# A change to a kernel

A Trainium2 kernel in raw Bass. Each change is traced through the code before it is run; then its result is given, and at the end why.

## The inputs

From the reference program:

~~~python
kernel_name = 'mk_seq_preln_d1_jaxref_r8_59a183'
~~~

The reference program's inputs, by name, type and shape:

~~~text
L0_attn_x: float32 [8, 512, 128]
L0_attn_qkv_w: float32 [128, 16, 192]
L0_attn_qkv_b: float32 [16, 192]
L0_attn_out_w: float32 [16, 64, 128]
L0_attn_out_b: float32 [128]
L0_ffn_Wqkv: float32 [6, 128, 3072]
L0_ffn_q_scale: float32 [6, 64]
L0_ffn_k_scale: float32 [6, 64]
L0_ffn_Wo: float32 [6, 1024, 128]
L0_ffn_ln_g: float32 [6, 128]
L0_ffn_ln_b: float32 [6, 128]
L0_ffn_W1: float32 [6, 128, 682]
L0_ffn_b1: float32 [6, 682]
L0_ffn_W2: float32 [6, 341, 128]
L0_ffn_b2: float32 [6, 128]
~~~

## The kernel

This version passes the check below. Parts that the changes do not touch are left out, as marked.

~~~python
from contextlib import ExitStack
import numpy as np
import concourse.bass as bass
from concourse import mybir
ALU = mybir.AluOpType
ACT = mybir.ActivationFunctionType
AX_X = mybir.AxisListType.X
F32 = mybir.dt.float32
BF16 = mybir.dt.bfloat16
P = 128
BATCH, SEQ, E = 8, 512, 128
HEADS, D = 16, 64
INNER = HEADS * D
PAIRS = HEADS // 2
QTILES = SEQ // P
DEPTH = 6
WINDOW = 32
DIM_INNER = int(E * 4 * 2 / 3)
HCH = -(-DIM_INNER // P)
HROWS = [min(P, DIM_INNER - P * i) for i in range(HCH)]
# ... lines 21 to 26 left out
KT_STEP = P - WINDOW
KTILES = (SEQ - P) // KT_STEP + 1
GROUPS = HEADS // 4
STEPS = GROUPS * KTILES
QK_CHUNKS = 4
QK_PER_ITEM = QTILES * QK_CHUNKS
# ... lines 33 to 38 stand in the diff
    inv_freq = f(1.0) / f(10000.0) ** (half / f(D))
    t = np.arange(SEQ, dtype=f)
    freqs = t[:, None] * inv_freq[None, :]
    base_scale = (half + f(0.4 * D)) / f(1.4 * D)
    power = (t - SEQ // 2) / f(WINDOW // 2)
    scale = base_scale[None, :] ** power[:, None]
# ... lines 45 to 56 left out
def build(nc, T, out, depth=DEPTH):
    ITEMS = depth * BATCH
    with ExitStack() as ctx:
# ... lines 60 to 68 left out
        w_out = sb("w_out", [P, PAIRS, E])
        w1 = sb("w1", [P, 2 * DIM_INNER])
        w2 = sb("w2", [P, HCH, E])
        qT = sb("qT", [P, PAIRS, SEQ])
        kT = sb("kT", [P, PAIRS, SEQ])
        V = sb("V", [P, KTILES, INNER])
        attnT = sb("attnT", [P, PAIRS, SEQ])
        qkn = sb("qkn", [P, 2, 2 * INNER])
# ... lines 77 to 83 left out
        hidden = sb("hidden", [P, HCH, SEQ])
# ... lines 85 to 91 left out
        identf = sb("identf", [P, P])
# ... lines 93 to 103 left out
        b1 = sb("b1", [P, 2, HCH, DEPTH])
        b2 = sb("b2", [P, DEPTH])
        xs = sb("xs", [P, SEQ])
        xin = sb("xin", [P, SEQ])
        xn = sb("xn", [P, SEQ])
        rstd = sb("rstd", [P, SEQ])
        n2 = sb("n2", [P, 2, 2 * HEADS])
        rn = sb("rn", [P, 2, 2 * HEADS])
        nm = sb("nm", [P, 4 * STEPS])
        rs = sb("rs", [P, 4 * STEPS])
        ri = sb("ri", [P, 4 * STEPS])
        x_tok = sb("x_tok", [P, QTILES, E])
        pj = [psum(f"pj{i}") for i in range(2)]
        pt = psum("pt")
# ... lines 118 to 128 stand in the diff
        S = {k: sem(k) for k in names}
        block = ctx.enter_context(nc.Block())
        def first(n):
            return isinstance(n, int) and n == 0
        def second(n):
            return isinstance(n, int) and n == 1
        def at(n, i):
            return (n, i) if i >= 0 else (n - 1, i + STEPS)
        @block.sync
        def _(sp):
            with nc.allow_non_contiguous_dma(reason="small vectors, once"):
                sp.dma_start(x_tok[:], T["x"][0].rearrange("(t p) e -> p t e", p=P)).then_inc(S["x_in"], 16)
                c = S["const_in"]
                sp.dma_start(identf[:], T["ident"]).then_inc(c, 16)
                sp.dma_start(mask_f, T["masks"]).then_inc(c, 16)
                for j in range(3):
                    sp.dma_start(w_qkv[:, 0, j * INNER:(j + 1) * INNER].rearrange("e (h d) -> e h d", d=D),
                                 T["a_qkv_w"][:, :, j * D:(j + 1) * D]).then_inc(S["wa_in"], 16)
                sp.dma_start(w_out[:], T["a_out_w"].rearrange("(c two) d e -> (two d) c e", two=2)).then_inc(S["wa_in"], 16)
                qkv_b = T["a_qkv_b"].rearrange("(c two) (j d) -> j two d c", two=2, j=3)
                for j, dst in enumerate((bq, bk, bv)):
                    for two in range(2):
                        sp.dma_start(dst[two * D:(two + 1) * D, :], qkv_b[j, two]).then_inc(c, 16)
# ... lines 152 to 160 left out
                for ag in range(2):
                    for i in range(HCH):
                        lo = ag * DIM_INNER + i * P
# ... lines 164 to 204 left out
        def _(pe):
            def mean(bank, k):
                pe.wait_ge(S["ln_src"], k + 1)
                pe.matmul(bank[:], mean_w[:], xin[:], start=True, stop=True).then_inc(S["ln_mean"], 1)
            def variance(bank, k):
                pe.wait_ge(S["ln_squared"], k + 1)
                pe.matmul(bank[:], mean_w[:], rstd[:], start=True, stop=True).then_inc(S["ln_var"], 1)
# ... lines 212 to 214 left out
            with pe.Fori(0, BATCH) as b:
# ... lines 216 to 222 left out
                def project_qk(c):
                    if c == 1:
                        pe.wait_ge(S["av_out"], b * (2 * QTILES) + 2 * QTILES)
                    elif c >= 2:
                        pe.wait_ge(S["aq_out"], b * PAIRS + c)
                    pe.matmul(pj[0][:], w_qkv[:, 0, c * P:(c + 1) * P], xn[:], start=True, stop=True).then_inc(S["aq_mm"], 1)
                    if c >= 2:
                        pe.wait_ge(S["ak_out"], b * PAIRS + c)
                    pe.matmul(pj[1][:], w_qkv[:, 0, INNER + c * P:INNER + (c + 1) * P], xn[:], start=True, stop=True).then_inc(S["ak_mm"], 1)
                def project_v(t, g):
                    if t == 0:
                        pe.wait_ge(S["aq_out"] if g == 0 else S["ak_out"], b * PAIRS + 1)
                    else:
                        pe.wait_ge(S["av_out"], b * (2 * QTILES) + 2 * t + g - 1)
                    lo = 2 * INNER + g * 512
                    pe.matmul(pj[g][:], xn[:, t * P:(t + 1) * P], w_qkv[:, 0, lo:lo + 512], start=True, stop=True).then_inc(S["av_mm"], 1)
# ... lines 239 to 249 left out
                def turn(s):
                    qt = s % QTILES
                    pe.wait_ge(S["a_norm"], b * A_STEPS + s + 1)
                    if s >= 2:
                        pe.wait_ge(S["a_pt_odd"] if s % 2 else S["a_pt_even"], b * (A_STEPS // 2) + s // 2)
                    for kt in range(qt + 1):
                        m = pe.transpose(pturn[s % 2][:, kt * P:(kt + 1) * P], prob[:, s % 4, kt * P:(kt + 1) * P], identf[:])
                    m.then_inc(S["a_turned"], 1)
                def weigh(h):
# ... lines 259 to 281 left out
                pe.wait_ge(S["a_o_out"], b * PAIRS + PAIRS)
                for c in range(PAIRS):
                    m = pe.matmul(pj[0][:], w_out[:, c], attnT[:, c], start=(c == 0), stop=(c == PAIRS - 1))
                m.then_inc(S["a_wo"], 1)
                mean(pj[1], b * 2 + 1)
                variance(pj[0], b * 2 + 1)
            def project_qk(n, t, c):
# ... lines 289 to 330 stand in the diff
                    pe.wait_ge(S["tqk_out"], n * QK_PER_ITEM + (kt + 1) * QK_CHUNKS)
                if not (first(n) and i < 2):
                    pe.wait_ge(S["exped"], n * STEPS + i - 1)
                pe.matmul(ps[i % 2][:], identb[:], band[:], start=True, stop=False, skip_group_check=True)
                r0 = kt * KT_STEP
                for j in range(4):
# ... lines 337 to 339 left out
                m.then_inc(S["scored"], 1)
            def turn(n, i):
                pe.wait_ge(S["pnorm"], n * STEPS + i + 1)
                if not (first(n) and i == 0):
                    pe.wait_ge(S["pt_out"], n * STEPS + i)
                for j in range(4):
                    m = pe.transpose(pt[:, j * P:(j + 1) * P], prob[:, i % 4, j * P:(j + 1) * P], identf[:])
                m.then_inc(S["pturned"], 1)
            def weigh(n, i):
                kt, g = divmod(i, GROUPS)
# ... lines 350 to 486 stand in the diff
            item(ITEMS - 1, after=False)
            last = ITEMS - 1
            turn(last, STEPS - 2)
            weigh(last, STEPS - 3)
# ... lines 491 to 505 stand in the diff
                    m = pe.transpose(px[:, t * P:(t + 1) * P], xin[:, t * P:(t + 1) * P], identf[:])
                m.then_inc(S["fin_turned"], 1)
        @block.vector
        def _(dve):
            def centre(bank, k):
                dve.wait_ge(S["ln_mean"], k + 1)
                dve.tensor_tensor(xn[:], xin[:], bank[:], ALU.subtract).then_inc(S["ln_centred"], 1)
            def shifted(base, dst, done):
                dve.tensor_scalar(dst[0:D, :], yT[0:D, bass.ds(base + 1, SEQ)], 1.0, None, ALU.mult)
                dve.tensor_scalar(dst[D:P, :], yT[D:P, bass.ds(base, SEQ)], 1.0, None, ALU.mult).then_inc(done, 1)
# ... lines 516 to 518 left out
            dve.memset(hidden[:], 0.0).then_inc(S["x1_stored"], 16)
# ... lines 520 to 571 left out
            def shift_for_qkv(n):
                if first(n):
                    dve.wait_ge(S["y0"], BATCH)
                else:
                    dve.wait_ge(S["v_mm"], n * V_PER_ITEM)
                shifted((n % BATCH) * YB, xs, S["xs_ok"])
            def rotate(n, t, c):
# ... lines 579 to 581 left out
                dve.wait_ge(S["squared"], u + 1)
                dve.tensor_reduce(n2[:, t % 2, 8 * c:8 * c + 8], sq[:, c % 2].rearrange("p (h d) -> p h d", d=D),
                                  AX_X, ALU.add).then_inc(S["summed"], 1)
                if not (first(n) and t == 0 and c < 2):
                    dve.wait_ge(S["added"], u - 1)
# ... lines 587 to 589 left out
                ts = tab_s[:, bass.ds(l, 1), r, t].rearrange("p o (s j) -> p o s j", s=2).to_broadcast([P, 8, 2, D // 2])
                dve.tensor_tensor(rot_c[:, c % 2].rearrange("p (h d) -> p h d", d=D), heads, tc, ALU.mult)
                dve.tensor_tensor(rot_s[:, c % 2].rearrange("p (h s j) -> p h s j", s=2, j=D // 2),
                                  swapped, ts, ALU.mult).then_inc(S["rotated"], 1)
                if c == QK_CHUNKS - 1:
                    dve.wait_ge(S["summed"], u + 1)
# ... lines 596 to 604 stand in the diff
                                  AX_X, ALU.max, negate=True).then_inc(S["maxed"], 1)
            def inverse_sum(n, i):
                dve.wait_ge(S["exped"], n * STEPS + i + 1)
                dve.reciprocal(ri[:, 4 * i:4 * i + 4], rs[:, 4 * i:4 * i + 4]).then_inc(S["recipd"], 1)
            def copy_turned(n, i):
                dve.wait_ge(S["pturned"], n * STEPS + i + 1)
                if not (first(n) and i < 2):
                    dve.wait_ge(S["pv_done"], n * STEPS + i - 1)
                dve.tensor_copy(probT[:, i % 2], pt[:].rearrange("p (h q) -> p h q", h=4)).then_inc(S["pt_out"], 1)
# ... lines 614 to 645 stand in the diff
                    row_max(n, i)
                    if i >= 1 or before:
# ... lines 648 to 715 stand in the diff
                rotate(0, 0, c)
            normalise(0, 0)
            for c in range(QK_CHUNKS):
                rotate(0, 1, c)
            item(0, before=False)
            with dve.Fori(1, ITEMS - 1) as n:
                item(n)
            item(ITEMS - 1, after=False)
            last = ITEMS - 1
            inverse_sum(last, STEPS - 1)
            copy_turned(last, STEPS - 2)
            copy_turned(last, STEPS - 1)
# ... lines 728 to 735 stand in the diff
            dve.wait_ge(S["y2"], ITEMS)
            for b in range(BATCH):
                if b >= 1:
                    dve.wait_ge(S["fin_out"], b)
                dve.wait_ge(S["x1_in"], b * 16 + 16)
                dve.tensor_tensor(xin[:], xs[:], yT[:, b * YB + 1:(b + 1) * YB], ALU.add).then_inc(S["fin_add"], 1)
        @block.scalar
        def _(act):
            def square_centred(k):
                act.wait_ge(S["ln_centred"], k + 1)
                act.activation(rstd[:], xn[:], ACT.Square).then_inc(S["ln_squared"], 1)
            def inverse_deviation(bank, k):
                act.wait_ge(S["ln_var"], k + 1)
                act.activation(rstd[:], bank[:], ACT.Ln, bias=eps_c[:, 0:1]).then_inc(S["ln_log"], 1)
                act.wait_ge(S["ln_log"], k + 1)
                act.activation(rstd[:], rstd[:], ACT.Exp, scale=-0.5).then_inc(S["ln_rstd"], 1)
# ... lines 752 to 754 left out
            with act.Fori(0, BATCH) as b:
                square_centred(b * 2)
                inverse_deviation(pj[0], b * 2)
                def copy_qk(c):
                    act.wait_ge(S["aq_mm"], b * PAIRS + c + 1)
                    act.activation(qT[:, c], pj[0][:], ACT.Identity, bias=bq[:, c:c + 1], scale=1.0 / 8.0).then_inc(S["aq_out"], 1)
                    act.wait_ge(S["ak_mm"], b * PAIRS + c + 1)
                    act.activation(kT[:, c], pj[1][:], ACT.Identity, bias=bk[:, c:c + 1]).then_inc(S["ak_out"], 1)
# ... lines 763 to 767 left out
                for s in range(A_STEPS + 5):
# ... lines 769 to 775 left out
                    if 2 <= s < A_STEPS + 2 and s % 2 == 1:
# ... lines 777 to 780 left out
                        act.activation(probT_a[:, h % 2, 0:qt + 1, qt * P:(qt + 1) * P],
                                       pturn[k % 2][:, 0:n].rearrange("p (k q) -> p k q", q=P), ACT.Copy).then_inc(S["a_pt_odd"], 1)
                    if s % (2 * QTILES) == 3 and s // (2 * QTILES) + 1 < PAIRS:
                        copy_qk(s // (2 * QTILES) + 1)
                    if s >= 5 and (s - 5) % (2 * QTILES) == 2 * QTILES - 1:
                        c = (s - 5) // (2 * QTILES)
                        act.wait_ge(S["a_pv"], b * HEADS + 2 * c + 2)
                        act.activation(attnT[:, c], po[c % 2][:], ACT.Identity, bias=bv[:, c:c + 1]).then_inc(S["a_o_out"], 1)
                square_centred(b * 2 + 1)
                inverse_deviation(pj[0], b * 2 + 1)
            def square(n, t, c):
                u = n * QK_PER_ITEM + t * QK_CHUNKS + c
                act.wait_ge(S["qk_mm"], u + 1)
                if not (first(n) and t == 0 and c < 2):
                    act.wait_ge(S["summed"], u - 1)
                act.activation(sq[:, c % 2], pj[c % 2][:], ACT.Square).then_inc(S["squared"], 1)
            def inverse_norm(n, t):
                act.wait_ge(S["n2_ok"], n * QTILES + t + 1)
# ... lines 799 to 810 stand in the diff
                    act.activation(V[:, kt, g * 512:(g + 1) * 512], pj[g][:], ACT.Copy).then_inc(S["v_out"], 1)
            def exponentials(n, i):
                act.wait_ge(S["maxed"], n * STEPS + i + 1)
                if not (first(n) and i < 4):
                    act.wait_ge(S["pturned"], n * STEPS + i - 3)
                for j in range(4):
# ... lines 817 to 913 stand in the diff
                if b >= 1:
                    act.wait_ge(S["stored"], b * 16)
                act.activation(x_tok[:], px[:].rearrange("p (t e) -> p t e", e=E), ACT.Copy).then_inc(S["fin_out"], 1)
        @block.gpsimd
        def _(pool):
            def add(n, t, c):
                pool.wait_ge(S["rotated"], n * QK_PER_ITEM + t * QK_CHUNKS + c + 1)
                if c == 0 and not (first(n) and t < 2):
                    pool.wait_ge(S["tqk"], n * QK_PER_ITEM + (t - 1) * QK_CHUNKS)
                pool.tensor_tensor(qkn[:, t % 2, c * 512:(c + 1) * 512], rot_c[:, c % 2], rot_s[:, c % 2], ALU.add).then_inc(S["added"], 1)
            def divide(n, i):
# ... lines 925 to 949 stand in the diff
            item(ITEMS - 1, after=False)
            divide(ITEMS - 1, STEPS - 1)
_INS = {'x': 'L0_attn_x', 'a_qkv_w': 'L0_attn_qkv_w', 'a_qkv_b': 'L0_attn_qkv_b', 'a_out_w': 'L0_attn_out_w',
        'a_out_b': 'L0_attn_out_b', 'Wqkv': 'L0_ffn_Wqkv', 'q_scale': 'L0_ffn_q_scale', 'k_scale': 'L0_ffn_k_scale',
        'Wo': 'L0_ffn_Wo', 'ln_g': 'L0_ffn_ln_g', 'ln_b': 'L0_ffn_ln_b', 'W1': 'L0_ffn_W1', 'b1': 'L0_ffn_b1',
        'W2': 'L0_ffn_W2', 'b2': 'L0_ffn_b2'}
# ... lines 956 to 976 left out
~~~

## The check

Each version is built for the chip and then run in the instruction-level simulator with its race detector on. The run must end, and the outputs must be finite and agree with the reference within bounds. A version can fail by a data race, a semaphore race, a deadlock, NaN or inf, wrong values, a read of memory that it has not written, or a refusal by the build. The simulator fills memory that was never written with NaN and refuses most reads of bytes that still belong to an earlier tile.

## Change 1, to the kernel above

~~~diff
--- before.py
+++ after.py
@@ -33,6 +33,16 @@
 V_PER_ITEM = 2 * KTILES
 O_PER_ITEM = 2 * KTILES
 A_STEPS = HEADS * QTILES
+QK_AT = {0: (0, 2, 0), 1: (0, 2, 1), 2: (0, 2, 2), 3: (0, 2, 3),
+         4: (0, 3, 0), 5: (0, 3, 1), 6: (0, 3, 2), 7: (0, 3, 3),
+         11: (1, 0, 0), 12: (1, 0, 1), 13: (1, 0, 2), 14: (1, 0, 3),
+         16: (1, 1, 0), 17: (1, 1, 1), 18: (1, 1, 2), 19: (1, 1, 3)}
+V_AT = {8: (0, 2), 9: (0, 3), 10: (0, 4), 15: (1, 0), 18: (1, 1)}
+NORM_AT = {1: (0, 1), 5: (0, 2), 9: (0, 3), 16: (1, 0)}
+TURN_AT = {(1, 1): (0, 1, 0), (2, 0): (0, 1, 1), (2, 1): (0, 1, 2), (3, 0): (0, 1, 3),
+           (5, 1): (0, 2, 0), (6, 0): (0, 2, 1), (6, 1): (0, 2, 2), (7, 0): (0, 2, 3),
+           (9, 1): (0, 3, 0), (10, 0): (0, 3, 1), (10, 1): (0, 3, 2), (11, 0): (0, 3, 3),
+           (16, 1): (1, 0, 0), (17, 0): (1, 0, 1), (17, 1): (1, 0, 2), (18, 0): (1, 0, 3)}
 def rotary_constants():
     f = np.float32
     half = np.arange(0, D, 2, dtype=f)
@@ -118,11 +128,12 @@
         px = psum("px")
         ps = [psum(f"ps{i}") for i in range(2)]
         po = [psum(f"po{i}") for i in range(2)]
+        pa, pf = po
         pturn = [pt, px]
         names = """const_in consts wa_in wq_in wl_in x_in x_turned x1_stored x1_in zeroed
             ln_src ln_mean ln_centred ln_squared ln_var ln_log ln_rstd ln_scaled ln_done
-            xs_ok qk_mm squared summed rotated added n2_ok rn_log rn_ok qk_ok tqk tqk_out
-            v_mm v_out scored maxed exped recipd pnorm pturned pt_out pv_done o_out wo_mm y1
+            xs_ok qk_mm squared summed rotated added n2_ok rn_log rn_ok q_normed k_normed tqk tqk_out
+            v_mm v_out scored maxed exped recipd pnorm pturned pt_out pv_done o_out wo_half y1
             gate_mm gate_out a_mm gelu prod w2_mm y2 tabs
             aq_mm aq_out ak_mm ak_out av_mm av_out a_scored a_maxed a_exped a_recip a_norm a_turned
             a_pt_even a_pt_odd a_pv a_o_out a_wo y0 fin_add fin_turned fin_out stored""".split()
@@ -289,42 +300,35 @@
                 if t == 0 and c == 0:
                     pe.wait_ge(S["xs_ok"], n + 1)
                     pe.wait_ge(S["wq_in"], 16 * (n // BATCH) + 16)
-                if c >= 2 or t == 2:
-                    pe.wait_ge(S["rotated"], n * QK_PER_ITEM + t * QK_CHUNKS + c - 1)
-                elif t == 0:
+                if t == 0 and c < 2:
                     if not first(n):
                         pe.wait_ge(S["v_out"], n * V_PER_ITEM - 1 + c)
+                elif t == 1:
+                    pe.wait_ge(S["v_out"], n * V_PER_ITEM + 1 + c)
                 else:
-                    pe.wait_ge(S["v_out"], n * V_PER_ITEM + (1 if t == 1 else 5) + c)
+                    pe.wait_ge(S["rotated"], n * QK_PER_ITEM + t * QK_CHUNKS + c - 1)
                 pe.matmul(pj[c % 2][:], xs[:, t * P:(t + 1) * P], w_qkv[:, bass.ds((n // BATCH + 1) % 2, 1), c * 512:(c + 1) * 512].rearrange("p o c -> p (o c)"),
                           start=True, stop=True).then_inc(S["qk_mm"], 1)
             def project_v(n, kt):
                 for g in range(2):
-                    if kt in (0, 1, 3):
-                        pe.wait_ge(S["rotated"], n * QK_PER_ITEM + {0: 1, 1: 3, 3: 4}[kt] * QK_CHUNKS - 1 + g)
+                    if kt < 3:
+                        before = {0: QK_CHUNKS, 1: QK_CHUNKS + 2, 2: 4 * QK_CHUNKS}[kt]
+                        pe.wait_ge(S["rotated"], n * QK_PER_ITEM + before - 1 + g)
                     else:
                         pe.wait_ge(S["v_out"], n * V_PER_ITEM + 2 * kt - 1 + g)
                     lo = 2 * INNER + g * 512
                     pe.matmul(pj[g][:], xs[:, kt * KT_STEP:kt * KT_STEP + P], w_qkv[:, bass.ds((n // BATCH + 1) % 2, 1), lo:lo + 512].rearrange("p o c -> p (o c)"),
                               start=True, stop=True).then_inc(S["v_mm"], 1)
-            def turn_qk(n, t):
-                pe.wait_ge(S["qk_ok"], n * QTILES + t + 1)
-                for j in range(QK_CHUNKS):
-                    if j >= 1 or t == 1 or (first(n) and t >= 1):
-                        pe.wait_ge(S["tqk_out"], n * QK_PER_ITEM + t * QK_CHUNKS + j)
-                    elif t == 0:
-                        if not first(n) and not second(n):
-                            pe.wait_ge(S["y2"], n - 1)
-                        elif second(n):
-                            pe.wait_ge(S["tqk_out"], QK_PER_ITEM)
-                    elif t == 2:
-                        pe.wait_ge(S["y1"], n)
-                    else:
-                        pe.wait_ge(S["gate_out"], (n - 1) * HCH + 2)
-                    for i in range(4):
-                        m = pe.transpose(px[:, i * P:(i + 1) * P],
-                                         qkn[:, t % 2, (4 * j + i) * P:(4 * j + i + 1) * P], identf[:])
-                    m.then_inc(S["tqk"], 1)
+            def turn_qk(n, t, j):
+                if j < 2:
+                    pe.wait_ge(S["q_normed"], n * QTILES + t + 1)
+                else:
+                    pe.wait_ge(S["k_normed"], n * (2 * QTILES) + 2 * t + j - 1)
+                if not (first(n) and t == 0 and j == 0):
+                    pe.wait_ge(S["tqk_out"], n * QK_PER_ITEM + t * QK_CHUNKS + j)
+                for i in range(4):
+                    m = pe.transpose(px[:, i * P:(i + 1) * P], qkn[:, t % 2, (4 * j + i) * P:(4 * j + i + 1) * P], identf[:])
+                m.then_inc(S["tqk"], 1)
             def score(n, i):
                 kt, g = divmod(i, GROUPS)
                 if g == 0 and kt < QTILES:
@@ -350,137 +354,91 @@
                 pe.wait_ge(S["pt_out"], n * STEPS + i + 1)
                 if g == 0:
                     pe.wait_ge(S["v_out"], n * V_PER_ITEM + 2 * kt + 2)
-                if g % 2 == 0 and not (first(n) and kt == 0):
-                    pe.wait_ge(S["o_out"], n * O_PER_ITEM + 2 * kt - 1 + g // 2)
+                if g % 2 == 0 and not (first(n) and i == 0):
+                    pe.wait_ge(S["o_out"], n * O_PER_ITEM + i // 2)
                 c0 = 0 if kt == 0 else WINDOW
                 for j in range(4):
                     h = 2 * (PAIRS // 2 * (g // 2) + j) + g % 2
                     col = j * P
-                    m = pe.matmul(po[g // 2][(g % 2) * D:(g % 2 + 1) * D, col + c0:col + P],
+                    m = pe.matmul(pa[(g % 2) * D:(g % 2 + 1) * D, col + c0:col + P],
                                   V[:, kt, h * D:(h + 1) * D], probT[:, i % 2, j, c0:P],
                                   start=True, stop=True, skip_group_check=True)
                 m.then_inc(S["pv_done"], 1)
-            def project_out(n, half, trailing=False):
-                if half == 0:
+            def project_out(n, c):
+                if c == 0:
                     pe.wait_ge(S["wl_in"], (n // BATCH + 1) * WL_DMAS)
-                    pe.wait_ge(S["o_out"], n * O_PER_ITEM + O_PER_ITEM)
-                    if trailing:
+                    if not first(n):
                         pe.wait_ge(S["y2"], n)
-                    else:
-                        pe.wait_ge(S["tqk_out"], (n + 1) * QK_PER_ITEM + 2 * QK_CHUNKS)
-                for c in range(4 * half, 4 * half + 4):
-                    m = pe.matmul(px[:], w_out[:, c], attnT[:, c], start=(c == 0), stop=(c == PAIRS - 1))
-                if half == 1:
-                    m.then_inc(S["wo_mm"], 1)
-            def ffn_mean(n, trailing=False):
-                if not trailing:
-                    pe.wait_ge(S["tqk_out"], (n + 1) * QK_PER_ITEM + 3 * QK_CHUNKS)
-                mean(px, n + 2 * BATCH)
-            def ffn_variance(n):
-                variance(px, n + 2 * BATCH)
-            def ffn_gate(n, i, trailing=False):
+                if c % 4 == 0:
+                    pe.wait_ge(S["o_out"], n * O_PER_ITEM + O_PER_ITEM - 1 + c // 4)
+                m = pe.matmul(pf[:], w_out[:, c], attnT[:, c], start=(c == 0), stop=(c == PAIRS - 1))
+                if c % 4 == 3:
+                    m.then_inc(S["wo_half"], 1)
+            def ffn_gate(n, i):
                 if i == 0:
                     pe.wait_ge(S["ln_done"], n + BATCH + 1)
-                elif i == 2 and not trailing:
-                    pe.wait_ge(S["tqk_out"], (n + 1) * QK_PER_ITEM + 4 * QK_CHUNKS)
                 else:
                     pe.wait_ge(S["gate_out"], n * HCH + i)
                 lo = DIM_INNER + i * P
-                pe.matmul(px[0:HROWS[i], :], w1[:, lo:lo + HROWS[i]], xn[:], start=True, stop=True).then_inc(S["gate_mm"], 1)
+                pe.matmul(pf[0:HROWS[i], :], w1[:, lo:lo + HROWS[i]], xn[:], start=True, stop=True).then_inc(S["gate_mm"], 1)
             def ffn_up(n, i):
                 if i == 0:
                     pe.wait_ge(S["gate_out"], n * HCH + HCH)
                 else:
                     pe.wait_ge(S["prod"], n * HCH + i)
-                pe.matmul(px[0:HROWS[i], :], w1[:, i * P:i * P + HROWS[i]], xn[:], start=True, stop=True).then_inc(S["a_mm"], 1)
-            def ffn_down(n):
-                pe.wait_ge(S["prod"], n * HCH + HCH)
-                for i in range(HCH):
-                    m = pe.matmul(px[:], w2[0:HROWS[i], i], hidden[0:HROWS[i], i], start=(i == 0), stop=(i == HCH - 1))
-                m.then_inc(S["w2_mm"], 1)
+                pe.matmul(pf[0:HROWS[i], :], w1[:, i * P:i * P + HROWS[i]], xn[:], start=True, stop=True).then_inc(S["a_mm"], 1)
+            def ffn_down(n, i):
+                if i == 0:
+                    pe.wait_ge(S["prod"], n * HCH + HCH)
+                m = pe.matmul(pf[:], w2[0:HROWS[i], i], hidden[0:HROWS[i], i], start=(i == 0), stop=(i == HCH - 1))
+                if i == HCH - 1:
+                    m.then_inc(S["w2_mm"], 1)
+            def ffn_share(n, i, half):
+                k = 2 * i + half
+                if 2 <= k < 6:
+                    project_out(n - 1, k - 2)
+                if 7 <= k < 11:
+                    project_out(n - 1, k - 3)
+                if k == 13:
+                    mean(pf, n - 1 + 2 * BATCH)
+                if k == 16:
+                    variance(pf, n - 1 + 2 * BATCH)
+                if 21 <= k < 24:
+                    ffn_gate(n - 1, k - 21)
+                if 26 <= k < 29:
+                    ffn_up(n - 1, k - 26)
+                if 31 <= k < 34:
+                    ffn_down(n - 1, k - 31)
             def item(n, before=True, after=True):
                 for i in range(STEPS):
                     score(n, i)
-                    if i >= 2 or before:
-                        turn(*at(n, i - 2))
-                    if i >= 3 or before:
-                        weigh(*at(n, i - 3))
-                    if i == 0:
-                        project_qk(n, 2, 0)
-                        project_qk(n, 2, 1)
-                    if i == 1:
-                        turn_qk(n, 1)
-                    if i == 2:
-                        project_qk(n, 2, 2)
-                    if i == 3:
-                        project_qk(n, 2, 3)
-                    if i == 4:
-                        project_v(n, 1)
+                    if i in V_AT and (after or not V_AT[i][0]):
+                        o, kt = V_AT[i]
+                        project_v(n + o, kt)
+                    for half in range(2):
+                        if i in QK_AT and half == (i in V_AT) and (after or not QK_AT[i][0]):
+                            o, t, c = QK_AT[i]
+                            project_qk(n + o, t, c)
+                        if (i, half) in TURN_AT and (after or not TURN_AT[i, half][0]):
+                            o, t, j = TURN_AT[i, half]
+                            turn_qk(n + o, t, j)
                         if before:
-                            project_out(n - 1, 0)
-                    if i == 5:
-                        if before:
-                            project_out(n - 1, 1)
-                        turn_qk(n, 2)
-                    if i == 6:
-                        project_v(n, 2)
-                        project_qk(n, 3, 0)
-                    if i == 7:
-                        project_qk(n, 3, 1)
-                        if before:
-                            ffn_mean(n - 1)
-                    if i == 8:
-                        project_qk(n, 3, 2)
-                    if i == 9:
-                        project_qk(n, 3, 3)
-                        if before:
-                            ffn_variance(n - 1)
-                    if i == 10:
-                        project_v(n, 3)
-                    if i == 11:
-                        if before:
-                            ffn_gate(n - 1, 0)
-                            ffn_gate(n - 1, 1)
-                        turn_qk(n, 3)
-                    if i == 12:
-                        project_v(n, 4)
-                        if before:
-                            ffn_gate(n - 1, 2)
-                    if i == 13 and after:
-                        project_qk(n + 1, 0, 0)
-                        project_qk(n + 1, 0, 1)
-                    if i == 14:
-                        if before:
-                            ffn_up(n - 1, 0)
-                        if after:
-                            project_qk(n + 1, 0, 2)
-                    if i == 15:
-                        if before:
-                            ffn_up(n - 1, 1)
-                        if after:
-                            project_qk(n + 1, 0, 3)
-                    if i == 16:
-                        if before:
-                            ffn_up(n - 1, 2)
-                        if after:
-                            project_v(n + 1, 0)
-                    if i == 17:
-                        if before:
-                            ffn_down(n - 1)
-                        if after:
-                            project_qk(n + 1, 1, 0)
-                    if i == 18 and after:
-                        project_qk(n + 1, 1, 1)
-                        turn_qk(n + 1, 0)
-                    if i == 19 and after:
-                        project_qk(n + 1, 1, 2)
-                        project_qk(n + 1, 1, 3)
+                            ffn_share(n, i, half)
+                        if half == 0:
+                            if i >= 2 or before:
+                                turn(*at(n, i - 2))
+                            if i >= 3 or before:
+                                weigh(*at(n, i - 3))
             for c in range(QK_CHUNKS):
                 project_qk(0, 0, c)
             project_v(0, 0)
-            turn_qk(0, 0)
-            for c in range(QK_CHUNKS):
-                project_qk(0, 1, c)
+            for j in range(QK_CHUNKS):
+                turn_qk(0, 0, j)
+            project_qk(0, 1, 0)
+            project_qk(0, 1, 1)
+            project_v(0, 1)
+            project_qk(0, 1, 2)
+            project_qk(0, 1, 3)
             item(0, before=False)
             with pe.Fori(1, ITEMS - 1) as n:
                 item(n)
@@ -491,15 +449,9 @@
             turn(last, STEPS - 1)
             weigh(last, STEPS - 2)
             weigh(last, STEPS - 1)
-            project_out(last, 0, trailing=True)
-            project_out(last, 1, trailing=True)
-            ffn_mean(last, trailing=True)
-            ffn_variance(last)
-            for i in range(HCH):
-                ffn_gate(last, i, trailing=True)
-            for i in range(HCH):
-                ffn_up(last, i)
-            ffn_down(last)
+            for i in range(STEPS):
+                for half in range(2):
+                    ffn_share(ITEMS, i, half)
             with pe.Fori(1, BATCH + 1) as b:
                 pe.wait_ge(S["fin_add"], b)
                 for t in range(QTILES):
@@ -596,9 +548,9 @@
                     dve.tensor_scalar(n2[:, t % 2], n2[:, t % 2], NORM_FLOOR, None, ALU.max).then_inc(S["n2_ok"], 1)
             def normalise(n, t):
                 dve.wait_ge(S["rn_ok"], n * QTILES + t + 1)
-                dve.wait_ge(S["added"], n * QK_PER_ITEM + (t + 1) * QK_CHUNKS)
-                v = qkn[:, t % 2].rearrange("p (h d) -> p h d", d=D)
-                dve.tensor_tensor(v, v, rn[:, t % 2].unsqueeze(2).to_broadcast([P, 2 * HEADS, D]), ALU.mult).then_inc(S["qk_ok"], 1)
+                dve.wait_ge(S["added"], n * QK_PER_ITEM + t * QK_CHUNKS + 2)
+                v = qkn[:, t % 2, 0:INNER].rearrange("p (h d) -> p h d", d=D)
+                dve.tensor_tensor(v, v, rn[:, t % 2, 0:HEADS].unsqueeze(2).to_broadcast([P, HEADS, D]), ALU.mult).then_inc(S["q_normed"], 1)
             def row_max(n, i):
                 dve.wait_ge(S["scored"], n * STEPS + i + 1)
                 dve.tensor_reduce(nm[:, 4 * i:4 * i + 4], ps[i % 2][:].rearrange("p (h k) -> p h k", h=4),
@@ -614,32 +566,28 @@
             def y_of(n):
                 return yT[:, bass.ds((n % BATCH) * YB + 1, SEQ)]
             def add_attention(n):
-                dve.wait_ge(S["wo_mm"], n + 1)
-                dve.tensor_tensor(y_of(n), y_of(n), px[:], ALU.add).then_inc(S["y1"], 1)
+                dve.wait_ge(S["wo_half"], 2 * n + 2)
+                dve.tensor_tensor(y_of(n), y_of(n), pf[:], ALU.add).then_inc(S["y1"], 1)
                 dve.wait_ge(S["y1"], n + 1)
                 shifted((n % BATCH) * YB, xin, S["ln_src"])
             def ffn_centre(n):
                 dve.wait_ge(S["ln_src"], n + 2 * BATCH + 1)
-                centre(px, n + 2 * BATCH)
+                centre(pf, n + 2 * BATCH)
             def ffn_scale(n):
                 l = n // BATCH
                 dve.wait_ge(S["ln_rstd"], n + 2 * BATCH + 1)
                 dve.tensor_tensor(xn[:], xn[:], rstd[:], ALU.mult).then_inc(S["ln_scaled"], 1)
                 dve.wait_ge(S["ln_scaled"], n + 1)
                 dve.tensor_scalar(xn[:], xn[:], ln_gb[:, 0, bass.ds(l, 1)], ln_gb[:, 1, bass.ds(l, 1)], ALU.mult, ALU.add).then_inc(S["ln_done"], 1)
-            def ffn_gate(n, i):
-                M = HROWS[i]
-                dve.wait_ge(S["gate_mm"], n * HCH + i + 1)
-                dve.tensor_scalar(hidden[0:M, i], px[0:M, :], b1[0:M, 1, i, bass.ds(n // BATCH, 1)], None, ALU.add).then_inc(S["gate_out"], 1)
             def ffn_product(n, i):
                 M = HROWS[i]
                 dve.wait_ge(S["gelu"], n + 1)
                 dve.wait_ge(S["a_mm"], n * HCH + i + 1)
-                dve.scalar_tensor_tensor(out=hidden[0:M, i], in0=px[0:M, :], scalar=b1[0:M, 0, i, bass.ds(n // BATCH, 1)],
+                dve.scalar_tensor_tensor(out=hidden[0:M, i], in0=pf[0:M, :], scalar=b1[0:M, 0, i, bass.ds(n // BATCH, 1)],
                                          in1=hidden[0:M, i], op0=ALU.add, op1=ALU.mult).then_inc(S["prod"], 1)
             def add_ffn(n):
                 dve.wait_ge(S["w2_mm"], n + 1)
-                dve.scalar_tensor_tensor(out=y_of(n), in0=px[:], scalar=b2[:, bass.ds(n // BATCH, 1)], in1=y_of(n),
+                dve.scalar_tensor_tensor(out=y_of(n), in0=pf[:], scalar=b2[:, bass.ds(n // BATCH, 1)], in1=y_of(n),
                                          op0=ALU.add, op1=ALU.add).then_inc(S["y2"], 1)
             def item(n, before=True, after=True):
                 for i in range(STEPS):
@@ -648,68 +596,28 @@
                         inverse_sum(*at(n, i - 1))
                     if i >= 2 or before:
                         copy_turned(*at(n, i - 2))
-                    if i == 0:
-                        normalise(n, 1)
-                        rotate(n, 2, 0)
-                    if i == 1:
-                        rotate(n, 2, 1)
-                    if i == 2:
-                        rotate(n, 2, 2)
-                    if i == 3:
-                        rotate(n, 2, 3)
-                    if i == 4:
-                        normalise(n, 2)
-                    if i == 5 and before:
-                        add_attention(n - 1)
-                    if i == 6:
-                        rotate(n, 3, 0)
-                    if i == 7:
-                        rotate(n, 3, 1)
-                    if i == 8:
-                        if before:
+                    if i in NORM_AT and (after or not NORM_AT[i][0]):
+                        o, t = NORM_AT[i]
+                        normalise(n + o, t)
+                    if i == 10 and after:
+                        shift_for_qkv(n + 1)
+                    if before:
+                        if i == 5:
+                            add_attention(n - 1)
+                        if i == 7:
                             ffn_centre(n - 1)
-                        rotate(n, 3, 2)
-                    if i == 9:
-                        rotate(n, 3, 3)
-                    if i == 10:
-                        normalise(n, 3)
-                        if before:
+                        if i == 9:
                             ffn_scale(n - 1)
-                    if i == 11 and before:
-                        ffn_gate(n - 1, 0)
-                        ffn_gate(n - 1, 1)
-                    if i == 12 and before:
-                        ffn_gate(n - 1, 2)
-                    if i == 13:
-                        if after:
-                            shift_for_qkv(n + 1)
-                            rotate(n + 1, 0, 0)
-                    if i == 14:
-                        if before:
+                        if i == 13:
                             ffn_product(n - 1, 0)
-                        if after:
-                            rotate(n + 1, 0, 1)
-                    if i == 15:
-                        if before:
                             ffn_product(n - 1, 1)
-                        if after:
-                            rotate(n + 1, 0, 2)
-                    if i == 16:
-                        if before:
+                        if i == 14:
                             ffn_product(n - 1, 2)
-                        if after:
-                            rotate(n + 1, 0, 3)
-                    if i == 17:
-                        if before:
+                        if i == 17:
                             add_ffn(n - 1)
-                        if after:
-                            normalise(n + 1, 0)
-                            rotate(n + 1, 1, 0)
-                    if i == 18 and after:
-                        rotate(n + 1, 1, 1)
-                    if i == 19 and after:
-                        rotate(n + 1, 1, 2)
-                        rotate(n + 1, 1, 3)
+                    if i in QK_AT and (after or not QK_AT[i][0]):
+                        o, t, c = QK_AT[i]
+                        rotate(n + o, t, c)
             shift_for_qkv(0)
             dve.wait_ge(S["tabs"], 1)
             for c in range(QK_CHUNKS):
@@ -728,8 +636,6 @@
             add_attention(last)
             ffn_centre(last)
             ffn_scale(last)
-            for i in range(HCH):
-                ffn_gate(last, i)
             for i in range(HCH):
                 ffn_product(last, i)
             add_ffn(last)
@@ -799,12 +705,11 @@
                 act.activation(rn[:, t % 2], n2[:, t % 2], ACT.Ln, scale=NORM_LIFT).then_inc(S["rn_log"], 1)
                 act.wait_ge(S["rn_log"], n * QTILES + t + 1)
                 act.activation(rn[:, t % 2], rn[:, t % 2], ACT.Exp, scale=-0.5, bias=lift_c[:, 0:1]).then_inc(S["rn_ok"], 1)
-            def copy_qk(n, t):
-                for j in range(QK_CHUNKS):
-                    act.wait_ge(S["tqk"], n * QK_PER_ITEM + t * QK_CHUNKS + j + 1)
-                    dst = (qT, kT)[j // 2]
-                    act.activation(dst[:, 4 * (j % 2):4 * (j % 2) + 4, t * P:(t + 1) * P],
-                                   px[:].rearrange("p (c q) -> p c q", c=4), ACT.Copy).then_inc(S["tqk_out"], 1)
+            def copy_qk(n, t, j):
+                act.wait_ge(S["tqk"], n * QK_PER_ITEM + t * QK_CHUNKS + j + 1)
+                dst = (qT, kT)[j // 2]
+                act.activation(dst[:, 4 * (j % 2):4 * (j % 2) + 4, t * P:(t + 1) * P],
+                               px[:].rearrange("p (c q) -> p c q", c=4), ACT.Copy).then_inc(S["tqk_out"], 1)
             def copy_v(n, kt):
                 for g in range(2):
                     act.wait_ge(S["v_mm"], n * V_PER_ITEM + 2 * kt + g + 1)
@@ -817,97 +722,77 @@
                     m = act.activation(prob[:, i % 4, j * P:(j + 1) * P], ps[i % 2][:, j * P:(j + 1) * P], ACT.Exp,
                                        bias=nm[:, 4 * i + j:4 * i + j + 1], accum_out=rs[:, 4 * i + j:4 * i + j + 1])
                 m.then_inc(S["exped"], 1)
-            def copy_out(n, kt, half):
-                act.wait_ge(S["pv_done"], n * STEPS + GROUPS * kt + 2 * half + 2)
-                if kt == 0 and half == 0 and not first(n):
-                    act.wait_ge(S["wo_mm"], n)
+            def copy_out(n, i):
+                act.wait_ge(S["pv_done"], n * STEPS + i + 1)
+                kt, half = i // GROUPS, (i % GROUPS) // 2
+                if kt == 0 and not first(n):
+                    act.wait_ge(S["wo_half"], 2 * n - 1 + half)
                 c0 = 0 if kt == 0 else WINDOW
                 act.activation(attnT[:, 4 * half:4 * half + 4, kt * KT_STEP + c0:kt * KT_STEP + P],
-                               po[half][:].rearrange("p (c q) -> p c q", c=4)[:, :, c0:P], ACT.Copy).then_inc(S["o_out"], 1)
+                               pa[:].rearrange("p (c q) -> p c q", c=4)[:, :, c0:P], ACT.Copy).then_inc(S["o_out"], 1)
+            def ffn_gate(n, i):
+                M = HROWS[i]
+                act.wait_ge(S["gate_mm"], n * HCH + i + 1)
+                act.activation(hidden[0:M, i], pf[0:M, :], ACT.Identity, bias=b1[0:M, 1, i, bass.ds(n // BATCH, 1)]).then_inc(S["gate_out"], 1)
             def gelu(n):
                 act.wait_ge(S["gate_out"], n * HCH + HCH)
                 act.activation(hidden[:], hidden[:], ACT.Gelu).then_inc(S["gelu"], 1)
                 act.preload_act_table_set("natural_log_exp_and_others")
+            def ffn_share(n, i):
+                if i == 7:
+                    square_centred(n - 1 + 2 * BATCH)
+                if i == 8:
+                    inverse_deviation(pf, n - 1 + 2 * BATCH)
+                if i == 10:
+                    ffn_gate(n - 1, 0)
+                if i == 11:
+                    ffn_gate(n - 1, 1)
+                    ffn_gate(n - 1, 2)
+                if i == 12:
+                    gelu(n - 1)
             def item(n, before=True, after=True):
                 for i in range(STEPS):
                     exponentials(n, i)
-                    if i % 2 == 1 and (i >= 5 or before):
-                        m, k = at(n, i - 5)
-                        copy_out(m, k // GROUPS, (k % GROUPS) // 2)
+                    if i % 2 == 0 and (i >= 4 or before):
+                        copy_out(*at(n, i - 3))
+                    if (i, 0) in TURN_AT and (after or not TURN_AT[i, 0][0]):
+                        o, t, j = TURN_AT[i, 0]
+                        copy_qk(n + o, t, j)
+                    if i in V_AT and (after or not V_AT[i][0]):
+                        o, kt = V_AT[i]
+                        copy_v(n + o, kt)
+                    if i in QK_AT and (after or not QK_AT[i][0]):
+                        o, t, c = QK_AT[i]
+                        square(n + o, t, c)
+                    if i - 1 in QK_AT and QK_AT[i - 1][2] == QK_CHUNKS - 1 and (after or not QK_AT[i - 1][0]):
+                        o, t, c = QK_AT[i - 1]
+                        inverse_norm(n + o, t)
                     if i == 0:
-                        square(n, 2, 0)
-                        square(n, 2, 1)
-                    if i == 1:
-                        copy_qk(n, 1)
-                    if i == 2:
-                        square(n, 2, 2)
-                    if i == 3:
-                        square(n, 2, 3)
-                        inverse_norm(n, 2)
-                    if i == 4:
-                        copy_v(n, 1)
-                    if i == 5:
-                        copy_qk(n, 2)
-                    if i == 6:
-                        copy_v(n, 2)
-                        square(n, 3, 0)
-                    if i == 7:
-                        square(n, 3, 1)
-                    if i == 8:
-                        if before:
-                            square_centred(n - 1 + 2 * BATCH)
-                        square(n, 3, 2)
-                    if i == 9:
-                        square(n, 3, 3)
-                        inverse_norm(n, 3)
-                        if before:
-                            inverse_deviation(px, n - 1 + 2 * BATCH)
-                    if i == 10:
-                        copy_v(n, 3)
-                    if i == 11:
-                        copy_qk(n, 3)
-                    if i == 12:
-                        copy_v(n, 4)
-                    if i == 13:
-                        if before:
-                            gelu(n - 1)
-                        if after:
-                            square(n + 1, 0, 0)
-                            square(n + 1, 0, 1)
-                    if i == 14 and after:
-                        square(n + 1, 0, 2)
-                    if i == 15 and after:
-                        square(n + 1, 0, 3)
-                    if i == 16 and after:
-                        inverse_norm(n + 1, 0)
-                        copy_v(n + 1, 0)
-                    if i == 17 and after:
-                        square(n + 1, 1, 0)
-                    if i == 18 and after:
-                        square(n + 1, 1, 1)
-                        copy_qk(n + 1, 0)
-                    if i == 19 and after:
-                        square(n + 1, 1, 2)
-                        square(n + 1, 1, 3)
-                        inverse_norm(n + 1, 1)
+                        inverse_norm(n, 1)
+                    if before:
+                        ffn_share(n, i)
+                    if (i, 1) in TURN_AT and (after or not TURN_AT[i, 1][0]):
+                        o, t, j = TURN_AT[i, 1]
+                        copy_qk(n + o, t, j)
             for c in range(QK_CHUNKS):
                 square(0, 0, c)
             inverse_norm(0, 0)
             copy_v(0, 0)
-            copy_qk(0, 0)
-            for c in range(QK_CHUNKS):
-                square(0, 1, c)
-            inverse_norm(0, 1)
+            for j in range(QK_CHUNKS):
+                copy_qk(0, 0, j)
+            square(0, 1, 0)
+            square(0, 1, 1)
+            copy_v(0, 1)
+            square(0, 1, 2)
+            square(0, 1, 3)
             item(0, before=False)
             with act.Fori(1, ITEMS - 1) as n:
                 item(n)
             item(ITEMS - 1, after=False)
-            last = ITEMS - 1
-            copy_out(last, KTILES - 1, 0)
-            copy_out(last, KTILES - 1, 1)
-            square_centred(last + 2 * BATCH)
-            inverse_deviation(px, last + 2 * BATCH)
-            gelu(last)
+            copy_out(ITEMS - 1, STEPS - 3)
+            copy_out(ITEMS - 1, STEPS - 1)
+            for i in range(STEPS):
+                ffn_share(ITEMS, i)
             act.wait_ge(S["fin_turned"], 1)
             for b in range(BATCH):
                 act.wait_ge(S["fin_turned"], b + 1)
@@ -925,25 +810,30 @@
                 pool.wait_ge(S["recipd"], n * STEPS + i + 1)
                 v = prob[:, i % 4].rearrange("p (h k) -> p h k", h=4)
                 pool.tensor_tensor(v, v, ri[:, 4 * i:4 * i + 4].unsqueeze(2).to_broadcast([P, 4, P]), ALU.mult).then_inc(S["pnorm"], 1)
+            def normalise(n, t):
+                pool.wait_ge(S["rn_ok"], n * QTILES + t + 1)
+                pool.wait_ge(S["added"], n * QK_PER_ITEM + (t + 1) * QK_CHUNKS)
+                for c in range(2):
+                    lo = INNER + c * 512
+                    v = qkn[:, t % 2, lo:lo + 512].rearrange("p (h d) -> p h d", d=D)
+                    pool.tensor_tensor(v, v, rn[:, t % 2, HEADS + 8 * c:HEADS + 8 * c + 8].unsqueeze(2).to_broadcast([P, 8, D]),
+                                       ALU.mult).then_inc(S["k_normed"], 1)
             def item(n, before=True, after=True):
                 for i in range(STEPS):
                     if i >= 1 or before:
                         divide(*at(n, i - 1))
-                    if i <= 3:
-                        add(n, 2, i)
-                    if 6 <= i <= 9:
-                        add(n, 3, i - 6)
-                    if 13 <= i <= 16 and after:
-                        add(n + 1, 0, i - 13)
-                    if 17 <= i <= 18 and after:
-                        add(n + 1, 1, i - 17)
-                    if i == 19 and after:
-                        add(n + 1, 1, 2)
-                        add(n + 1, 1, 3)
+                    if i in NORM_AT and (after or not NORM_AT[i][0]):
+                        o, t = NORM_AT[i]
+                        normalise(n + o, t)
+                    if i in QK_AT and (after or not QK_AT[i][0]):
+                        o, t, c = QK_AT[i]
+                        add(n + o, t, c)
             pool.wait_ge(S["y0"], BATCH)
             for t in range(2):
                 for c in range(QK_CHUNKS):
                     add(0, t, c)
+                if t == 0:
+                    normalise(0, 0)
             item(0, before=False)
             with pool.Fori(1, ITEMS - 1) as n:
                 item(n)
~~~

### Trace

1. The hunks, in order.
 - Tables `QK_AT`, `V_AT`, `NORM_AT`, `TURN_AT` are new.
 - `pa, pf = po` splits the po banks. `qk_ok` becomes `q_normed` and `k_normed`; `wo_mm` becomes `wo_half`.
 - PE: pj waits in `project_qk`/`project_v`; `turn_qk` per chunk on px; `weigh` only in pa; `project_out` and all FFN matmuls in pf; new `item`, prologue and tail.
 - DVE: `normalise` covers only the q half; the gate copy leaves; FFN reads pf.
 - ACT: `copy_qk` per chunk, `copy_out` from pa, new `ffn_gate`, `ffn_share`.
 - Pool: new `normalise` for the k half of qkn.

2. Constants: KT_STEP=96, KTILES=5, STEPS=20, QK_PER_ITEM=16, V_PER_ITEM=O_PER_ITEM=10, HCH=3 with rows 128, 128, 85, ITEMS=48.

3. pj banks. PE order for an item is t0c0..c3 (previous steps 11-14), V0 (15), t1c0, t1c1 (16, 17), V1 then t1c2 (18), t1c3 (19), t2 (0-3), t3 (4-7), V2, V3, V4 (8-10).
 - t1 waits `v_out` 1+c. For c=0,1 that is V0; for c=2,3 it is 3,4, which is V1.
 - t2c0 waits `rotated` 7, which is t1c2. t3c0 waits 11, which is t2c2.
 - V0 waits rotated 3,4; V1 waits 5,6 (t1c0, t1c1); V2 waits 15,16; V3 waits v_out 5,6; V4 waits 7,8. The next t0c0 waits v_out 10n-1.
 Each wait names the last reader of that bank. `rotate` itself waits `squared`, so the ACT reader is covered too.

4. px. Does any chunk overwrite an uncopied one? `turn_qk` waits `tqk_out` at 16n+4t+j, exactly all earlier copies. ACT copies (i,0) before (i,1), the order of PE. Nothing else in the item loop writes px now, so the removed `y1`, `y2` and `gate_out` waits guarded a sharing that is gone.

5. qT/kT and V. Chunks of t1 finish at step 3, before score(4), which waits 16n+8; t2 by step 7 and t3 by step 11. t0 of n+1 is written at 16-18. Its columns 0..127 are last read by kt=1, steps 4-7, and `tqk` comes from a later PE instruction; the Trainium skill's TensorE page states that matmuls complete in program order. V[0] is rewritten at 15 after weighs at steps 3-6, V[1] at 18 after weighs at 7-10, and V[4] at step 10 after the previous item's weighs ended at step 2.

6. qkn, n2 and rn. The q normalise waits `added` 16n+4t+2, chunks 0 and 1, and touches columns 0:1024. Pool waits all four chunks and touches 1024:2048, so the writes are disjoint. The wait on `added` also covers Pool's own read-after-write. `turn_qk` with j=2 waits k_normed 8n+2t+1 and j=3 waits 2t+2.
 Can ACT overwrite rn while Pool still reads it? `inverse_norm(n,2)` at ACT step 4 writes rn[:,0], read by Pool for t0. ACT already ran copy_qk(n,0,3), whose `tqk` follows `k_normed` 8n+2. For t3 (step 8) copy_qk(n,1,3) was at step 3; for the next t0 (15) t2 ended at 7; for the next t1 (step 0) t3 ended at 11. n2 reuse lies behind DVE's own `rn_ok` wait at steps 16, 1, 5, 9. `add` with c=0 waits `tqk` of t-2.

7. pa. weigh(n,i), i even, waits o_out 10n+i//2; i=2 needs 10n+1, copy_out(1). ACT copies i=1 at step 4, 3 at 6, ..., 15 at 18, then 17 and 19 at steps 0 and 2 of the next item. weigh(16) sits at PE step 19, after copy_out(15) at ACT 18; weigh(n,0) at step 3 follows copy_out(n-1,19) at step 2. No cycle forms.

8. attnT. project_out(n-1,0..3) runs at k=2..5 (steps 1, 2) and waits o_out ending in 9, copy_out(17), the last of half 0. Chunks 4..7 run at k=7..10 and wait 10. copy_out(n,1) waits wo_half 2n-1 and copy_out(n,3) waits 2n: these are the reads of channels 0..3 and 4..7. Later kt follow in ACT order.

9. pf chain.
 - project_out c=0 waits y2 for the previous item; add_attention waits wo_half 2(n-1)+2.
 - mean (6, half 1) waits ln_src, after y1. Centre is DVE 7; square is ACT 7; variance (8, half 0) waits ln_squared, which follows ln_centred.
 - inverse_deviation at ACT 8, scale at DVE 9, gate 0 (10, half 1) waits ln_done.
 - gates 1, 2 at step 11 wait gate_out 1, 2; up 0 waits 3; up 1, 2 wait prod 1, 2; down (15 half 1 to 16 half 1) waits prod 3; add_ffn is at DVE 17.
 Every reader of pf finishes before its next write. The open accumulation groups interleave only with matmuls in other banks, and the PSUM page's `first_mm` clears only its own bank.

10. Deadlock trips. ACT step 10 has copy_out(7), px chunk, V4, gate 0, px chunk. PE step 10 issues V4, chunk, weigh(7), chunk, gate 0. The second chunk needs only the first copied, so ACT can be served. At ACT step 11, gate 2 waits for PE after weigh(8), which needs copy_turned(8) from DVE 10 and copy_out(7) from ACT 10. At DVE 13, product 1 waits up 1 (13, half 1), and weigh(10) between them needs copy_turned(10) of DVE 12. At DVE 10 the shift waits v_mm for V4, issued early in PE step 10.

11. Prologue and tail. PE issues t0, V0, four turns, t1c0, t1c1, V1, t1c2, t1c3; ACT matches, with inverse_norm(0,1) as the `i == 0` call and DVE's normalise at step 1. In the tail PE runs `ffn_share(ITEMS, ...)` after weigh(last, 19). ACT runs copy_out 17, 19, then square, deviation, gates and gelu, matching DVE's sequence. Counts end at o_out 480 and wo_half 96.

12. ACT `ffn_gate`. Its operands are PSUM input, SBUF output and a [M,1] bias from `b1`, legal for ScalarE. The `hidden` memset on DVE precedes it through `ln_done` and `gate_mm`. The previous ffn_down reads of `hidden` precede it through w2_mm, y2 and project_out. `gelu` waits gate_out 3.

13. The sync lines 164 to 204, which reload weights, are left out; whether they name a removed semaphore cannot be seen, and the verdict does not rest on them.

14. Nothing printed breaks an order. The riskiest new access is Pool's read of rn against ACT's rewrite, closed by `k_normed` inside `turn_qk` and the `tqk` wait in `copy_qk`. Next is pf shared by three engines, closed by the chain in step 9. The forecast is that the version passes.

Verdict before the run: it passes the check (chance of passing: 88 in 100).

### Result

The version passed the check.

## Why change 1 passed

A near version deadlocked:

~~~text
DeadlockException: Deadlock detected!
simulate(): machine quiescent with 16 timeline(s) still parked — deadlock:
  Core 0: PE waits for ACT, ACT waits for PE.
  The program has branches, so an instruction said to be still to come may never run.
  Core 0: PE is stuck at I-1580 (Matmult, kernel.py:310): v_out (Sem133) is 12 and must be >= 13. ACT I-5572 (Activation, kernel.py:716) would add 1, but comes 2 instructions after I-5568, where ACT is stuck; 17 more instructions would add to it.
  Core 0: ACT is stuck at I-5568 (Activation, kernel.py:7
~~~

From that version to this one:

~~~diff
--- before.py
+++ after.py
@@ -416,8 +416,8 @@
                         o, kt = V_AT[i]
                         project_v(n + o, kt)
-                    if i in QK_AT and (after or not QK_AT[i][0]):
-                        o, t, c = QK_AT[i]
-                        project_qk(n + o, t, c)
                     for half in range(2):
+                        if i in QK_AT and half == (i in V_AT) and (after or not QK_AT[i][0]):
+                            o, t, c = QK_AT[i]
+                            project_qk(n + o, t, c)
                         if (i, half) in TURN_AT and (after or not TURN_AT[i, half][0]):
                             o, t, j = TURN_AT[i, half]
~~~

The riskiest place is step 18, the only step in both `V_AT` and `QK_AT`. There PE runs `project_v(n + 1, 1)` and also `project_qk(n + 1, 1, 2)`, which waits for v_out 10(n+1)+3, the first half of `copy_v(n + 1, 1)`. ACT reaches that copy only after `copy_out(n, 15)` and `copy_qk(n + 1, 0, 3)`. These need `weigh(n, 15)` and `turn_qk(n + 1, 0, 3)`, both in half 0 of PE step 18.

The test `half == (i in V_AT)` puts `project_qk` in half 1 at step 18, behind both, so ACT can get through. Elsewhere in `QK_AT` it stays in half 0.

The near version issued `project_qk` before the `half` loop. Its message shows PE needing v_out 13 with 12 present: item 1, t=1, c=2, reached at step 18 of item 0. The increment to 13 lies two instructions past the one where ACT is stuck. That is likely `copy_out(0, 15)`, since `copy_qk` and `copy_v` come next; the message is cut off before naming the semaphore. PE waited for ACT's copy while ACT waited for work queued behind PE's wait. The code and message decide this: a wait on an in-order queue must not stand ahead of work its producer needs.

On a chip. No chip run of this version is shown, and a pass in the simulator leaves that open.

The trace in hindsight. The forecast was right. The decisive trip was not traced. Step 3 lists "V1 then t1c2 (18)" and step 7 places `copy_out(15)` at ACT 18, but no step joins them. Step 7's "No cycle forms" is true here without the step 18 run, and step 10 tests only steps 10, 11 and 13.

Step 10 is false in "The second chunk needs only the first copied". That chunk is `turn_qk(n, 3, 2)`, which also waits for k_normed 8n+7, supplied by Pool's `normalise(n, 3)` at step 9.

The other recounted bank, copy and pf numbers hold. Step 13 leaves the weight loads in unprinted lines; the pass settles in the simulator that they name no missing semaphore and do not block the run.

To carry over. When work is interleaved across in-order engine queues from shared tables, run every step where two tables coincide, and check that no wait is issued ahead of work that the awaited engine must consume first.
